# A change to a kernel

A Trainium2 kernel in raw Bass. Each change is traced through the code before it is run; then its result is given, and at the end why.

## The inputs

From the reference program:

~~~python
kernel_name = 'mk_sandwich_d1_jaxref_r4_3895c6'
_drawn_inputs = setup_inputs
def setup_inputs(seed: int=0):
    np.random.seed(seed)
    _w = jnp.asarray
    def _L0_attn_setup():
        import jax, jax.numpy as jnp
        import numpy as np
        import math
        B, S, D = (4, 512, 256)
        H = 16
        HD = D // H
        DL = 64
        LAMBDA_DECAY = 0.01
        key = jax.random.key(seed)
        ks = jax.random.split(key, 8)
        sc = lambda fan_in: 1.0 / math.sqrt(fan_in)
        return {'x': jax.random.normal(ks[0], (B, S, D), dtype=jnp.float32), 'W_q': jax.random.normal(ks[1], (D, D), dtype=jnp.float32) * sc(D), 'W_k': jax.random.normal(ks[2], (D, D), dtype=jnp.float32) * sc(D), 'W_v': jax.random.normal(ks[3], (D, D), dtype=jnp.float32) * sc(D), 'W_o': jax.random.normal(ks[4], (D, D), dtype=jnp.float32) * sc(D), 'W_down_kv': jax.random.normal(ks[5], (D, DL), dtype=jnp.float32) * sc(D), 'W_up_k': jax.random.normal(ks[6], (DL, D), dtype=jnp.float32) * sc(DL), 'W_up_v': jax.random.normal(ks[7], (DL, D), dtype=jnp.float32) * sc(DL)}
    _L0_attn_in = _L0_attn_setup()
    def _L0_ffn_setup():
        import jax, jax.numpy as jnp
        import numpy as np
        HIDDEN = 256
        N_ROUTED = 16
        N_SHARED = 2
        TOP_K = 2
        MID_R = HIDDEN // 4
        MID_S = HIDDEN // 2
        key = jax.random.key(seed)
        ks = jax.random.split(key, 8)
        s = 0.02
        return {'x': jax.random.normal(ks[0], (2, 256, HIDDEN), dtype=jnp.float32), 'router_w': jax.random.normal(ks[1], (HIDDEN, N_ROUTED), dtype=jnp.float32) * s, 'wg_r': jax.random.normal(ks[2], (N_ROUTED, HIDDEN, MID_R), dtype=jnp.float32) * s, 'wu_r': jax.random.normal(ks[3], (N_ROUTED, HIDDEN, MID_R), dtype=jnp.float32) * s, 'wd_r': jax.random.normal(ks[4], (N_ROUTED, MID_R, HIDDEN), dtype=jnp.float32) * s, 'wg_s': jax.random.normal(ks[5], (N_SHARED, HIDDEN, MID_S), dtype=jnp.float32) * s, 'wu_s': jax.random.normal(ks[6], (N_SHARED, HIDDEN, MID_S), dtype=jnp.float32) * s, 'wd_s': jax.random.normal(ks[7], (N_SHARED, MID_S, HIDDEN), dtype=jnp.float32) * s}
    _L0_ffn_in = _L0_ffn_setup()
    _d = {'L0_attn_x': _L0_attn_in['x'], 'L0_attn_W_q': _L0_attn_in['W_q'], 'L0_attn_W_k': _L0_attn_in['W_k'], 'L0_attn_W_v': _L0_attn_in['W_v'], 'L0_attn_W_o': _L0_attn_in['W_o'], 'L0_attn_W_down_kv': _L0_attn_in['W_down_kv'], 'L0_attn_W_up_k': _L0_attn_in['W_up_k'], 'L0_attn_W_up_v': _L0_attn_in['W_up_v'], 'L0_ffn_router_w': _L0_ffn_in['router_w'], 'L0_ffn_wg_r': _L0_ffn_in['wg_r'], 'L0_ffn_wu_r': _L0_ffn_in['wu_r'], 'L0_ffn_wd_r': _L0_ffn_in['wd_r'], 'L0_ffn_wg_s': _L0_ffn_in['wg_s'], 'L0_ffn_wu_s': _L0_ffn_in['wu_s'], 'L0_ffn_wd_s': _L0_ffn_in['wd_s']}
    _x0 = _d['L0_attn_x']
    _d['L0_attn_x'] = jax.random.normal(jax.random.fold_in(jax.random.key(seed), 1), (2, 2048, 256), dtype=_x0.dtype)
    del _x0
    return _d
def setup_inputs(seed=0):
    import zlib
    import numpy as np
    out = dict(_drawn_inputs(seed))
    spreads = {}
    factors = {}
    for name, (base, spread) in spreads.items():
        noise = np.random.default_rng([zlib.crc32(name.encode()), seed]).standard_normal(out[name].shape)
        drawn = base * np.exp(spread * noise) if base else spread * noise
        out[name] = jnp.asarray(drawn.astype(out[name].dtype))
    for name, factor in factors.items():
        out[name] = (out[name] * factor).astype(out[name].dtype)
    return out
~~~

## The kernel

This version passes the check below. Parts that the changes do not touch are left out, as marked.

~~~python
import numpy as np
import concourse.bass as bass
from concourse import mybir
from contextlib import ExitStack
F32 = mybir.dt.float32
U32 = mybir.dt.uint32
I32 = mybir.dt.int32
BF16 = mybir.dt.bfloat16
ALU = mybir.AluOpType
ACT = mybir.ActivationFunctionType
AX = mybir.AxisListType
P = 128
B, S, D = 2, 2048, 256
T = B * S
H, HD = 16, 16
LAT = 64
DECAY = 0.01
KD = D // P
STRIP = 32
KT = S // P
CH = 512
QC = S // CH
CT = CH // P
NB = T // CH
NE, MR = 16, 64
NSH, MS = 2, 128
HT = (NSH * MS + NE * MR) // P
EPT = P // MR
# ... lines 29 to 34 stand in the diff
    with ctx:
        sb = lambda n, s, d=F32: ctx.enter_context(nc.sbuf_tensor(n, s, d))
        sem = lambda n: ctx.enter_context(nc.semaphore(n))
        ident = sb("ident", [P, P])
        small = sb("small", [P, 1152])
        xT = sb("xT", [P, KD, T])
        V_all = sb("V_all", [P, B * H, KT, HD])
        decay = sb("decay", [P, 2, S])
        w_qk = sb("w_qk", [P, 2, KD, D])
        w_unit = sb("w_unit", [P, 2, KD, P])
        stack = sb("stack", [P, 2, 4, S], BF16)
        part = sb("part", [P, 2, 2, 3, CH], BF16)
        work = sb("work", [P, 13312])
        ps = ctx.enter_context(nc.psum_tensor("ps", [P, 8, CH], F32))
        dram = lambda n, s: nc.dram_tensor(n, s, F32, kind="Internal").ap()
        attn_dram = dram("attn_dram", [T, D])
        parts_dram = nc.dram_tensor("parts_dram", [4, 3, B * H, HD, S], BF16, kind="Internal").ap()
        common = dict(nc=nc, io=io, sb=sb, sem=sem, ident=ident, xT=xT, V_all=V_all, decay=decay, small=small,
                      w_qk=w_qk, w_unit=w_unit, stack=stack, part=part, work=work, ps=ps,
                      attn_dram=attn_dram, parts_dram=parts_dram)
        prologue(**common)
        attention(**common)
        router(**common)
        experts(**common)
def carve(t, at, *shape):
    n = int(np.prod(shape))
    v = t[:, at:at + n]
    names = "abcd"[:len(shape)]
# ... lines 63 to 69 stand in the diff
    w_kv = carve(work, 1536, KD, D)
    w_kvT = carve(work, 2048, KD, D)
    w_dn = carve(work, 2560, KD, LAT)
    w_uk = carve(work, 2688, D)
    w_uv = carve(work, 2944, D)
    w_cT = carve(work, 3200, D)
    w_veff = carve(work, 3456, KD, D)
    xin = carve(work, 4096, 4, CT, D)
    xn = carve(work, 8192, 2, CT, D)
    bn = carve(small, 0, NB, CT, 6)
    mv = carve(small, 192, NB, CT, 2)
# ... lines 81 to 92 stand in the diff
    with nc.Block() as block:
        @block.sync
        def _(sp):
            sp.dma_start(ident[:, :], io["c_ident"]).then_inc(ident_in, 16)
            for dst, name in ((w_k, "L0_attn_W_k"), (w_v, "L0_attn_W_v"), (w_dn, "L0_attn_W_down_kv"), (w_q, "L0_attn_W_q")):
# ... lines 98 to 129 stand in the diff
            for n in range(NB):
                dve.wait_ge(x_in[n % 4], 16 * (n // 4 + 1))
                for j in range(CT):
                    i = nc.vector.bn_stats(bn[:, n, j], xin[:, n % 4, j])
                i.then_inc(stats, 1)
                dve.wait_ge(stats, n + 1)
                for j in range(CT):
# ... lines 137 to 150 stand in the diff
            pe.wait_ge(kv_sum, 1)
            for k in range(KD):
                for i in range(KD):
                    m = nc.tensor.transpose(ps[:, 0, k * D + i * P:k * D + (i + 1) * P], w_kv[:, i, k * P:(k + 1) * P], ident[:, :])
            m.then_inc(kvT_ps, 1)
            pe.wait_ge(kvT_sb, 1)
            for k in range(KD):
                m = nc.tensor.matmul(ps[0:LAT, 1, 0:D], w_dn[:, k], w_kvT[:, k], start=k == 0, stop=k == KD - 1)
            m.then_inc(cT_ps, 1)
            pe.wait_ge(cT_sb, 1)
            for bank, up in ((2, w_uk), (3, w_uv)):
# ... lines 162 to 168 stand in the diff
                for k in range(KD):
# ... lines 170 to 194 stand in the diff
                for i in range(2):
                    act.wait_ge(v_ps, 2 * n + i + 1)
                    b, kt = divmod(n * CT + 2 * i, KT)
                    for j in range(2):
                        v = nc.scalar.copy(V_all[:, b * H:(b + 1) * H, kt + j], ps[:, 6 + i, j * D:(j + 1) * D].rearrange("p (h d) -> p h d", h=H))
                    v.then_inc(v_sb, 1)
def attention(nc, io, sb, sem, ident, xT, V_all, decay, small, w_qk, w_unit, stack, part, work, ps, attn_dram, parts_dram, **_):
    probs = carve(work, 0, 3, S)
    diag_s = carve(work, 6144, 2, S)
# ... lines 204 to 206 left out
    split = carve(work, 12288, 2, CH)
# ... lines 208 to 215 left out
    mrow3 = carve(small, 736, 3 * P // 2).bitcast(BF16).rearrange("p (i q) -> p i q", i=3)
    bound = carve(small, 928, 2)
    bound_new = carve(small, 930, 2)
    bound_all = carve(small, 932, 2)
    after_bd = carve(small, 934, 1)
    flags = carve(small, 936, B * H // 2 + 1).bitcast(I32)
    QL, QU, KL, KU = range(4)
    ACC = 6
    names = ("vg w proj_ps proj_free prep_link prep_sb sc_ps exp_done pv_done o_sb oT_ps rden_sb att_sb d_ps d_sb "
# ... lines 225 to 231 stand in the diff
    HALF = S // 2
    NHALF = 2 * NSTEP
    NPAIR = B * H // 2
    PPU = P // HD // 2
    ROWS = 6 * HD
    SCALE = 1.0 / D ** 0.5
    chunk = lambda c: slice(c * CH, (c + 1) * CH)
    def guarded(eng, slot, body, counts):
        eng.wait_ge(cst_in, 2 * 16)
# ... lines 241 to 267 left out
    def pairs(eng, pair):
        pair(0, True, True, False)
        with eng.Fori(1, NPAIR - PPU) as it:
            pair(it, True, False, False)
        with eng.Fori(NPAIR - PPU, NPAIR - 1) as it:
            pair(it, False, False, False)
        pair(NPAIR - 1, False, False, True)
    with nc.Block() as block:
        @block.sync
# ... lines 277 to 294 stand in the diff
                sp.dma_start(dst[bass.ds(it // (H // 2), 1), bass.ds(it % (H // 2), 1)].rearrange("b u p t d -> p (b u t) d"), att).then_inc(s_["att_out"], 16)
            def shift_rows(m, par):
                wait(sp, "mx_link", 4 * (m + 1))
                for q in (QL, QU):
# ... lines 299 to 311 stand in the diff
                    n = it * 2 + par
                    end = last and par
                    if not end:
# ... lines 315 to 327 stand in the diff
            store_att(NPAIR - 1)
            wait(sp, "att_out", 16 * NPAIR)
        @block.gpsimd
        def _(pool):
            prime(pool, "dg", "bd_all", "vg", "w", "att_out", "stk0", "stk1", "out0", "out1", "mx_rows")
            def values(m, par):
# ... lines 334 to 340 stand in the diff
            pool.wait_ge(vg_set, 2)
            values(0, 0)
            def bounds(slot):
                wait(pool, "bd", slot + 1)
                nc.gpsimd.tensor_tensor(after_bd, bound[:, 0:1], bound[:, 1:2], ALU.mult)
                nc.gpsimd.partition_all_reduce(bound_all, bound, P, bass.bass_isa.ReduceOp.max).then_inc(s_["bd_all"], 1)
            def place_diagonal(n, par, kt):
# ... lines 348 to 350 left out
                at = slice(kt * P, (kt + 1) * P)
                nc.gpsimd.tensor_tensor(probs[:, probs_of(par, kt), at], diag_s[:, par, at], ones, ALU.mult).then_inc(s_["dg"], 1)
            nc.gpsimd.memset(ones, 1.0).then_inc(vg_set, 1)
            pool.wait_ge(vg_set, 3)
            bounds(0)
            def pair(it, prep, first, last):
                for par in range(2):
                    n = it * 2 + par
# ... lines 359 to 365 stand in the diff
                            values(n + 1, 1 - par)
                        if kt == KT - 4 and par == 0:
                            bounds(it + 1)
            pairs(pool, pair)
        @block.vector
        def _(dve):
            prime(dve, *"proj_free prep_link prep_sb o_sb rden_sb att_sb d_sb mx_mul mx_red mx_all mx_neg mx_link mx_part z_add bd bd_link flag".split())
            def prepare(c, which, k, bank):
                at = slice(c * CH, (c + 1) * CH) if isinstance(c, int) else bass.ds(c * CH, CH)
                pt = part[:, which]
                wait(dve, "prep_sb", k)
                wait(dve, "proj_ps", k + 1)
                wait(dve, f"out{which}", k // 2 * 32)
                nc.vector.tensor_tensor(split[:, 0], ps[:, bank], decay[:, which, at], ALU.mult)
                nc.vector.tensor_tensor(split[:, 1], ps[:, bank], decay[:, 1 - which, at], ALU.mult)
                nc.vector.tensor_reduce(bound_new[:, which:which + 1], ps[:, bank], AX.X, ALU.max, apply_absolute_value=True).then_inc(s_["proj_free"], 1)
                wait(dve, "proj_free", k + 1)
                nc.vector.tensor_tensor(bound[:, which:which + 1], bound[:, which:which + 1], bound_new[:, which:which + 1], ALU.max)
                nc.vector.tensor_copy(pt[:, :, 0], split).then_inc(s_["prep_link"], 1)
                wait(dve, "prep_link", 3 * k + 1)
                nc.vector.tensor_tensor(split, split, pt[:, :, 0], ALU.subtract).then_inc(s_["prep_link"], 1)
                wait(dve, "prep_link", 3 * k + 2)
                nc.vector.tensor_copy(pt[:, :, 1], split).then_inc(s_["prep_link"], 1)
                wait(dve, "prep_link", 3 * k + 3)
                nc.vector.tensor_tensor(pt[:, :, 2], split, pt[:, :, 1], ALU.subtract).then_inc(s_["prep_sb"], 1)
            def set_flag(slot):
                wait(dve, "bd_all", slot + 1)
                nc.vector.tensor_tensor(bound_new[:, 0:1], bound_all[:, 0:1], bound_all[:, 1:2], ALU.mult).then_inc(s_["bd_link"], 1)
                wait(dve, "bd_link", slot + 1)
                at = flags[:, slot:slot + 1] if isinstance(slot, int) else flags[:, bass.ds(slot, 1)]
                nc.vector.tensor_scalar(at, bound_new[:, 0:1], SAFE, None, ALU.is_gt).then_inc(s_["flag"], 1)
            def normalise(m, par):
                wait(dve, "pv_done", (m + 1) * NSTEP)
                nc.vector.tensor_copy(O_sb, ps[:, ACC + par]).then_inc(s_["o_sb"], 1)
                wait(dve, "oT_ps", m + 1)
                oT = ps[:, ACC + par].rearrange("p (j c d) -> p j c d", j=CT, c=QC)
                nc.vector.reciprocal(rden, oT[:, :, :, HD]).then_inc(s_["rden_sb"], 1)
                wait(dve, "rden_sb", m + 1)
                if par == 0:
                    wait(dve, "att_out", m // 2 * 16)
                dst = att[:, :, par * HD:(par + 1) * HD].rearrange("p (c j) d -> p j c d", c=QC)
                nc.vector.tensor_tensor(dst, oT[:, :, :, 0:HD], rden.unsqueeze(3).to_broadcast([P, CT, QC, HD]),
                                        ALU.mult).then_inc(s_["att_sb"], 1)
            def diagonals(m, par, bank):
                if not isinstance(m, int) or m > 1:
                    wait(dve, "dg", (m - 1) * KT)
                for c in range(QC):
                    wait(dve, "d_ps", m * QC + c + 1)
                    nc.vector.tensor_tensor(diag_s[:, par, chunk(c)].rearrange("p (j m) -> p j m", m=P),
                                            ps[:, bank].rearrange("p (j m) -> p j m", m=P),
                                            dmask.unsqueeze(1).to_broadcast([P, CT, P]), ALU.mult).then_inc(s_["d_sb"], 1)
            def maxima(m, par, bank):
                for t in range(KT):
                    for kc in range(QC):
                        wait(dve, "mx_ps", m * (KT * QC) + t * QC + kc + 1)
                        if kc == t // CT:
                            blk = ps[:, bank, t % CT * P:(t % CT + 1) * P]
                            nc.vector.tensor_tensor(blk, blk, dmaskT, ALU.mult).then_inc(s_["mx_mul"], 1)
                            wait(dve, "mx_mul", m * KT + t + 1)
                        nc.vector.tensor_reduce(mpart[:, t, kc:kc + 1], ps[:, bank], AX.X, ALU.max).then_inc(s_["mx_red"], 1)
                wait(dve, "mx_red", (m + 1) * (KT * QC))
                nc.vector.tensor_reduce(mneg[:, 0:KT], mpart, AX.X, ALU.max).then_inc(s_["mx_all"], 1)
                wait(dve, "mx_all", m + 1)
                nc.vector.tensor_scalar(mneg[:, 0:KT], mneg[:, 0:KT], -1.0, None, ALU.mult).then_inc(s_["mx_neg"], 1)
# ... lines 430 to 436 left out
                wait(dve, "mx_link", 4 * m + 2)
                nc.vector.tensor_tensor(mleft[0:KT], mrow[0:KT], mrow3[0:KT, 0], ALU.subtract).then_inc(s_["mx_link"], 1)
                wait(dve, "mx_link", 4 * m + 3)
                nc.vector.tensor_copy(mrow3[0:KT, 1], mleft[0:KT]).then_inc(s_["mx_part"], 1)
                wait(dve, "mx_part", m + 1)
                nc.vector.tensor_tensor(mrow3[0:KT, 2], mleft[0:KT], mrow3[0:KT, 1], ALU.subtract).then_inc(s_["mx_link"], 1)
# ... lines 443 to 459 stand in the diff
            diagonals(0, 0, ACC + 1)
            guarded(dve, 0, lambda: maxima(0, 0, ACC + 1), counts)
            def pair(it, prep, first, last):
                for par in range(2):
                    n = it * 2 + par
                    idle = ACC + 1 - par
                    if not (first and par == 0):
# ... lines 467 to 475 stand in the diff
                    if not (last and par):
                        diagonals(n + 1, 1 - par, idle)
                        guarded(dve, it + par, lambda: maxima(n + 1, 1 - par, idle), counts)
            pairs(dve, pair)
            normalise(B * H - 1, 1)
        @block.tensor
        def _(pe):
            prime(pe, *"proj_ps sc_ps pv_done oT_ps d_ps mx_ps mxT_ps z_ps".split())
            def project(at, which, bank):
                for k in range(KD):
                    m = nc.tensor.matmul(ps[:, bank], w_unit[:, which, k], xT[:, k, at:at + CH] if isinstance(at, int) else xT[:, k, bass.ds(at, CH)],
                                         start=k == 0, stop=k == KD - 1)
                m.then_inc(s_["proj_ps"], 1)
# ... lines 489 to 502 left out
            def transposes(m, par):
                wait(pe, "o_sb", m + 1)
                for j in range(CT):
                    i = nc.tensor.transpose(ps[:, ACC + par, j * P:(j + 1) * P], O_sb[:, j * P:(j + 1) * P], ident[:, :])
                i.then_inc(s_["oT_ps"], 1)
# ... lines 508 to 513 left out
            def maxima(m, par, bank):
                for t in range(KT):
                    for kc in range(QC):
# ... lines 517 to 520 left out
                        for a, z, q, k in ((lo, mid, QL, KL), (mid, hi, QU, KU)):
                            if a < z:
                                i = nc.tensor.matmul(ps[:, bank, a - lo:z - lo], stack[0:ROWS, par, q, t * P:(t + 1) * P],
                                                     stack[0:ROWS, par, k, a:z], start=True, stop=True)
                        i.then_inc(s_["mx_ps"], 1)
                wait(pe, "mx_neg", m + 1)
                nc.tensor.transpose(ps[:, bank, 0:P], mneg, ident[:, :]).then_inc(s_["mxT_ps"], 1)
                wait(pe, "mx_link", 4 * m + 1)
                wait(pe, "mx_rows", (m + 1) * (6 * 16))
                for c in range(QC):
                    if c:
# ... lines 532 to 550 stand in the diff
                for par in range(2):
                    n = it * 2 + par
                    idle = ACC + 1 - par
                    end = last and par
                    wait(pe, "vg", n + 1)
                    for s in range(NSTEP):
                        scores(par, n, s, 0)
                        if s >= 2:
                            products(par, n, s - 2)
                        elif not (first and par == 0):
                            products(1 - par, n - 1, NSTEP - 2 + s)
                        scores(par, n, s, 1)
                        if s == 2 and not (first and par == 0):
                            transposes(n - 1, 1 - par)
# ... lines 565 to 585 stand in the diff
                    if not end:
                        wait(pe, "d_sb", (n + 2) * QC)
                        guarded(pe, it + par, lambda: maxima(n + 1, 1 - par, idle), counts)
            pairs(pe, pair)
            for s in (NSTEP - 2, NSTEP - 1):
                products(1, B * H - 1, s)
            transposes(B * H - 1, 1)
        @block.scalar
        def _(act):
            prime(act, "exp_done", "dexp")
            def pair(it, prep, first, last):
                for par in range(2):
# ... lines 598 to 600 left out
                    nc.scalar.activation(diag_s[:, par], diag_s[:, par], ACT.Exp, scale=SCALE).then_inc(s_["dexp"], 1)
                    for s in range(NSTEP):
                        for half in range(2):
# ... lines 604 to 606 left out
                            src = ps[:, half_of(s, half):half_of(s, half) + 2].rearrange("p a b -> p (a b)")
# ... lines 608 to 618 left out
def router(nc, io, sem, ident, xT, V_all, decay, small, w_qk, w_unit, stack, part, work, ps, attn_dram, **_):
# ... lines 620 to 626 left out
    xn = carve(work, 6144, CT, D)
# ... lines 628 to 636 left out
    mhalf, neg_mean, shift2 = carve(small, 80, CT), carve(small, 84, CT), carve(small, 88, CT)
# ... lines 638 to 648 left out
    s_ = {n: sem("r_" + n) for n in names}
    wait = lambda eng, name, v: eng.wait_ge(s_[name], v + PRIME)
    prime = lambda eng, *ns: [eng.sem_inc(s_[n], PRIME) for n in ns]
    a_in, xr_in, c_in = [sem(f"a_in{i}") for i in range(2)], [sem(f"xr_in{i}") for i in range(2)], sem("c_in")
    aT_ps, y_ps, dve_c, ve1, rs1, x1_sb, ve2, rs2, sh2, xn_sb = (sem(n) for n in (
        "aT_ps", "y_ps", "dve_c", "ve1", "rs1", "x1_sb", "ve2", "rs2", "sh2", "xn_sb"))
    top_c, lsub_sb, ex_sb, comb_sb, comb_ps, comb_out, pool_set = (sem(n) for n in (
        "top_c", "lsub_sb", "ex_sb", "comb_sb", "comb_ps", "comb_out", "pool_set"))
    ffn_in = sem("ffn_in")
# ... lines 658 to 673 left out
    with nc.Block() as block:
        @block.sync
        def _(sp):
            sp.dma_start(at_in[:, 0], a_dram[:, 0]).then_inc(a_in[0], 16)
            sp.dma_start(w_o, io["L0_attn_W_o"].rearrange("(k p) n -> p k n", p=P)).then_inc(c_in, 16)
            sp.dma_start(x_in[:, 0], x_dram[:, 0]).then_inc(xr_in[0], 16)
            sp.dma_start(at_in[:, 1], a_dram[:, 1]).then_inc(a_in[1], 16)
            sp.dma_start(w_r, io["L0_ffn_router_w"].rearrange("(k p) n -> p k n", p=P)).then_inc(c_in, 16)
            sp.dma_start(iota, io["c_iota"]).then_inc(c_in, 16)
            sp.dma_start(sel_f, io["c_sel"]).then_inc(c_in, 16)
            sp.dma_start(x_in[:, 1], x_dram[:, 1]).then_inc(xr_in[1], 16)
            rows = lambda w: w.rearrange("(k p) m -> p k m", p=P)
            def reload(n, par):
                sp.wait_ge(aT_ps, n + 1)
                sp.dma_start(at_in[:, par], a_dram[:, bass.ds(n + 2, 1)].rearrange("p o j d -> p (o j) d")).then_inc(a_in[par], 16)
                sp.wait_ge(x1_sb, n + 1)
                sp.dma_start(x_in[:, par], x_dram[:, bass.ds(n + 2, 1)].rearrange("p o j d -> p (o j) d")).then_inc(xr_in[par], 16)
            def expert_weights(i, first, count):
                r, s = ("L0_ffn_wg_r", "L0_ffn_wu_r")[i], ("L0_ffn_wg_s", "L0_ffn_wu_s")[i]
                for e in range(first, first + count):
                    if e < NSH:
                        dst, src = w_up[:, i, :, e], io[s][e]
                    else:
                        e -= NSH
                        dst, src = w_up[:, i, :, NSH + e // EPT, (e % EPT) * MR:(e % EPT + 1) * MR], io[r][e]
                    sp.dma_start(dst, rows(src)).then_inc(ffn_in, 16)
# ... lines 700 to 710 left out
            sp.dma_start(w_dn[:, 0:NSH], io["L0_ffn_wd_s"].rearrange("e m d -> m e d")).then_inc(ffn_in, 16)
            sp.dma_start(w_dn[:, NSH:], io["L0_ffn_wd_r"].rearrange("(h e) m d -> (e m) h d", e=EPT)).then_inc(ffn_in, 16)
            sp.wait_ge(ffn_in, 16 * (2 * NW + 2))
        @block.gpsimd
        def _(pool):
            nc.gpsimd.memset(mhalf, -0.5).then_inc(pool_set, 1)
            nc.gpsimd.tensor_copy(ident_b, ident[:, :]).then_inc(pool_set, 1)
            pool.wait_ge(pool_set, 2)
            def body(n, par, i):
                pool.wait_ge(ve1, n + 1)
                nc.gpsimd.tensor_tensor(rstd1, var1, mhalf, ALU.pow).then_inc(rs1, 1)
                pool.wait_ge(ve2, n + 1)
                nc.gpsimd.tensor_tensor(rstd2, var2, mhalf, ALU.pow).then_inc(rs2, 1)
                pool.wait_ge(rs2, n + 1)
                nc.gpsimd.tensor_tensor(shift2, neg_mean, rstd2, ALU.mult).then_inc(sh2, 1)
# ... lines 726 to 729 left out
        def _(dve):
# ... lines 731 to 770 left out
            done = [0]
            def step(ins):
                done[0] += 1
                ins.then_inc(top_c, 1)
                dve.wait_ge(top_c, done[0])
            bc = lambda v, w: v.unsqueeze(2).to_broadcast([P, NT, w])
            dve.wait_ge(c_in, 4 * 16)
            wait(dve, "lg_sb", NB)
            step(nc.vector.tensor_reduce(lmax, lg, AX.X, ALU.max))
            nc.vector.tensor_tensor(lg, lg, bc(lmax, NE), ALU.subtract).then_inc(lsub_sb, 1)
# ... lines 781 to 801 left out
            nc.vector.tensor_tensor(comb3[:, :, 2 * NE:], comb, comb3[:, :, NE:2 * NE], ALU.subtract).then_inc(comb_sb, 1)
            for n in range(0, NB, 2):
                dve.wait_ge(comb_ps, n + 1)
                nc.vector.tensor_copy(combT[:, n * CH:(n + 1) * CH], ps[0:3 * NE, n]).then_inc(comb_out, 1)
        @block.tensor
        def _(pe):
# ... lines 808 to 816 left out
            def project(n, par):
                wait(pe, "aT_sb", 2 * n + 2)
                wait(pe, "y_used", n - 1)
                for j in range(CT):
                    for k in range(KD):
                        m = nc.tensor.matmul(y_of(par, j), aT[:, k, j * P:(j + 1) * P], w_o[:, k], start=k == 0, stop=k == KD - 1)
                m.then_inc(y_ps, 1)
# ... lines 824 to 854 left out
            wait(pe, "lg_sb", NB)
# ... lines 856 to 860 left out
        def _(act):
# ... lines 862 to 874 left out
            def copy_normed(n):
                wait(act, "x2_ps", n + 1)
                wait(act, "lg_ps", n)
                for k in range(KD):
                    nc.scalar.copy(x2s[:, k], ps[:, 6 + k])
                    nc.scalar.copy(xT[:, k, rows_of(n)], ps[:, 6 + k]).then_inc(s_["x2_sb"], 1)
# ... lines 881 to 895 left out
            for n in range(1, NB, 2):
                act.wait_ge(comb_ps, n + 1)
                nc.scalar.copy(combT[:, n * CH:(n + 1) * CH], ps[0:3 * NE, n]).then_inc(comb_out, 1)
# ... lines 899 to 904 left out
def experts(nc, io, sem, xT, V_all, decay, small, w_unit, part, stack, work, ps, **_):
# ... lines 906 to 914 left out
    mv = carve(small, 32, CT, 2)
    ve = carve(small, 48, CT)
    rs = carve(small, 56, CT)
    mhalf = carve(small, 64, CT)
    g_ps, u_ps, c_ps, gate_sb, hu_sb, h_sb, dn_ps = (sem(n) for n in (
        "g_ps", "u_ps", "c_ps", "gate_sb", "hu_sb", "h_sb", "dn_ps"))
    fchain, fve, frs, fzn, fres, half3 = (sem(n) for n in ("fchain", "fve", "frs", "fzn", "fres", "half3"))
    out_done = [sem(f"out_done{i}") for i in range(2)]
# ... lines 923 to 928 left out
    with nc.Block() as block:
        @block.sync
        def _(sp):
            def body(n, par, i):
                sp.wait_ge(fres, n + 1)
                sp.dma_start(out_dram[:, bass.ds(n, 1)].rearrange("p o j d -> p (o j) d"), res[:, par]).then_inc(out_done[par], 16)
            loop(sp, body)
            for par in range(2):
                sp.wait_ge(out_done[par], 16 * NB // 2 + PRIME)
        @block.gpsimd
        def _(pool):
            for par in range(2):
                pool.sem_inc(out_done[par], PRIME)
            nc.gpsimd.memset(mhalf, -0.5).then_inc(half3, 1)
            pool.wait_ge(half3, 1)
            def body(n, par, i):
                pool.wait_ge(fve, n + 1)
                nc.gpsimd.tensor_tensor(rs, ve, mhalf, ALU.pow).then_inc(frs, 1)
            loop(pool, body)
        @block.scalar
        def _(act):
# ... lines 950 to 960 left out
        def _(pe):
            pe.sem_inc(dn_ps, PRIME)
            def body(n, par, i):
                for h in range(HT):
# ... lines 965 to 981 left out
                    if h >= NSH:
                        e = h - NSH
                        nc.tensor.matmul(ps[:, 4 + h % 2], sel[:, e], combT[:, bass.ds(n * CH, CH)], start=True, stop=True).then_inc(c_ps, 1)
# ... lines 985 to 994 left out
        def _(dve):
            for own in (hu_sb, h_sb, fzn):
                dve.sem_inc(own, PRIME)
            def body(n, par, i):
                dve.wait_ge(dn_ps, n + PRIME)
                for h in range(HT):
                    dve.wait_ge(u_ps, n * HT + h + 1)
                    dve.wait_ge(gate_sb, n * HT + h + 1 + PRIME)
                    nc.vector.tensor_tensor(hid[:, par, h], gate[:, h % 2], ps[:, 2 + h % 2], ALU.mult).then_inc(hu_sb, 1)
                    if h >= NSH:
                        dve.wait_ge(c_ps, n * NR + h - NSH + 1)
                        dve.wait_ge(hu_sb, n * HT + h + 1 + PRIME)
                        nc.vector.tensor_tensor(hid[:, par, h], hid[:, par, h], ps[:, 4 + h % 2], ALU.mult).then_inc(h_sb, 1)
# ... lines 1008 to 1018 left out
                nc.vector.tensor_tensor(ve, ve, mv[:, :, 1], ALU.add).then_inc(fve, 1)
# ... lines 1020 to 1030 left out
def constants():
    t = np.arange(S, dtype=np.float64) - S // 2
    decay = np.exp(np.array([-DECAY, DECAY])[:, None, None] * np.broadcast_to(t, (STRIP, S)))
# ... lines 1034 to 1038 left out
    out = {"c_ident": np.eye(P), "c_decay": decay, "c_diag": np.stack([diag, diag.T]), "c_sel": np.tile(sel, (3, 1, 1)),
           "c_iota": np.tile(np.arange(NE), (P, 1))}
    return {k: np.ascontiguousarray(v, dtype=np.float32) for k, v in out.items()}
def kernel(**inputs):
# ... lines 1043 to 1047 left out
    arrays, io = {}, {}
    for name, a in [(n, _np.ascontiguousarray(inputs[n])) for n in _INS] + list(constants().items()):
        arrays[f"in_{name}"] = a
        io[name] = nc.dram_tensor(f"in_{name}", a.shape, _mybir.dt.from_np(a.dtype), kind="ExternalInput").ap()
    io["out"] = nc.dram_tensor("out_0", (B, S, D), _mybir.dt.float32, kind="ExternalOutput").ap()
# ... lines 1053 to 1055 left out
~~~

## The check

Each version is built for the chip and then run in the instruction-level simulator with its race detector on. The run must end, and the outputs must be finite and agree with the reference within bounds. A version can fail by a data race, a semaphore race, a deadlock, NaN or inf, wrong values, a read of memory that it has not written, or a refusal by the build. The simulator fills memory that was never written with NaN and refuses most reads of bytes that still belong to an earlier tile.

## Change 1, to the kernel above

~~~diff
--- before.py
+++ after.py
@@ -29,6 +29,9 @@
 LN_EPS = 1e-5
 TOP_EPS = 1e-9
 SAFE = 60.0
+STACK_ROWS = 6 * HD
+STACK_DMAS = 24
+BF16_ONES = float(np.array([0x3F803F80], np.uint32).view(np.float32)[0])
 PRIME = 2
 def emit(nc, io):
     ctx = ExitStack()
@@ -63,7 +66,18 @@
     if len(shape) > 1:
         v = v.rearrange(f"p ({' '.join(names)}) -> p {' '.join(names)}", **{k: s for k, s in zip(names[1:], shape[1:])})
     return v
-def prologue(nc, io, sem, ident, xT, V_all, decay, small, w_qk, work, ps, **_):
+def chunk_at(c):
+    return slice(c * CH, (c + 1) * CH) if isinstance(c, int) else bass.ds(c * CH, CH)
+def store_parts(sp, parts_dram, part, rows, cols, which, done):
+    for a in range(2):
+        dst = parts_dram[2 * which + a].rearrange("i h d s -> i (h d) s")[:, rows, cols]
+        sp.dma_start(dst.rearrange("i r s -> r i s"), part[:, which, a]).then_inc(done, 16)
+def load_stack(sp, stack, parts_dram, m, par, done):
+    for kind in range(4):
+        for row, pt in enumerate((0, 0, 0, 1, 1, 2) if kind < 2 else (0, 1, 2, 0, 1, 0)):
+            src = parts_dram[kind, pt, bass.ds(m, 1)].rearrange("o d s -> (o d) s")
+            sp.dma_start(stack[row * HD:(row + 1) * HD, par, kind, :], src).then_inc(done, 16)
+def prologue(nc, io, sem, ident, xT, V_all, decay, small, w_qk, w_unit, stack, part, work, ps, parts_dram, **_):
     w_k = carve(work, 0, KD, D)
     w_v = carve(work, 512, KD, D)
     w_q = carve(work, 1024, KD, D)
@@ -81,12 +95,20 @@
     ve = carve(small, 256, NB, CT)
     rs = carve(small, 288, NB, CT)
     mhalf = carve(small, 320, CT)
+    neg_mean = carve(small, 324, NB, CT)
+    shift = carve(small, 356, NB, CT)
+    bound = carve(small, 928, 2)
+    bound_new = carve(small, 930, 2)
+    split = carve(work, 12288, 2, CH)
     ident_in, w_in, dec_in = sem("ident_in"), sem("w_in"), sem("dec_in")
     dec_ones = sem("dec_ones")
     x_in = [sem(f"x_in{i}") for i in range(4)]
     kv_sum, kvT_ps, kvT_sb = sem("kv_sum"), sem("kvT_ps"), sem("kvT_sb")
     cT_ps, cT_sb, eff_ps, eff_sb = sem("cT_ps"), sem("cT_sb"), sem("eff_ps"), sem("eff_sb")
     stats, aggr, var_eps, rstd, xn_ready = sem("stats"), sem("aggr"), sem("var_eps"), sem("rstd"), sem("xn_ready")
+    proj_ps, proj_free, prep_link, prep_sb, w_set, bound_set, rows_set, shift_c, stack_in = (sem("p_" + n) for n in (
+        "proj_ps", "proj_free", "prep_link", "prep_sb", "w_set", "bound_set", "rows_set", "shift_c", "stack_in"))
+    parts_out = [sem(f"p_out{i}") for i in range(2)]
     half_set, xT_ps, xT_sb, v_ps, v_sb = sem("half_set"), sem("xT_ps"), sem("xT_sb"), sem("v_ps"), sem("v_sb")
     x_dram = io["L0_attn_x"].rearrange("b s d -> (b s) d").rearrange("(n j p) d -> n p j d", j=CT, p=P)
     rows = lambda w: w.rearrange("(k p) n -> p k n", p=P)
@@ -98,32 +120,71 @@
                 sp.dma_start(dst, rows(io[name])).then_inc(w_in, 16)
             sp.dma_start(w_uk[0:LAT], io["L0_attn_W_up_k"]).then_inc(w_in, 16)
             sp.dma_start(w_uv[0:LAT], io["L0_attn_W_up_v"]).then_inc(w_in, 16)
-            for n in range(NB):
+            def load_block(n):
                 if n >= 4:
                     sp.wait_ge(xn_ready, n - 3)
                 sp.dma_start(xin[:, n % 4], x_dram[n]).then_inc(x_in[n % 4], 16)
+            for n in range(4):
+                load_block(n)
             for r in range(P // STRIP):
                 for sign in range(2):
                     sp.dma_start(decay[STRIP * r:STRIP * (r + 1), sign, :], io["c_decay"][sign]).then_inc(dec_in, 16)
+            for n in range(4, NB):
+                load_block(n)
+            for k in range(2 * QC):
+                sp.wait_ge(prep_sb, k + 1)
+                c, which = divmod(k, 2)
+                store_parts(sp, parts_dram, part, slice(0, P), chunk_at(c), which, parts_out[which])
+            for which in range(2):
+                sp.wait_ge(parts_out[which], 2 * 16 * QC)
+            load_stack(sp, stack, parts_dram, 0, 0, stack_in)
             sp.wait_ge(w_in, 6 * 16)
-            sp.wait_ge(dec_in, 8 * 16)
+            sp.wait_ge(stack_in, 16 * STACK_DMAS)
         @block.gpsimd
         def _(pool):
             nc.gpsimd.memset(mhalf, -0.5).then_inc(half_set, 1)
             pool.wait_ge(half_set, 1)
             for n in range(NB):
                 pool.wait_ge(var_eps, n + 1)
-                nc.gpsimd.tensor_tensor(rs[:, n], ve[:, n], mhalf, ALU.pow).then_inc(rstd, 1)
+                nc.gpsimd.tensor_tensor(rs[:, n], ve[:, n], mhalf, ALU.pow).then_inc(shift_c, 1)
+                pool.wait_ge(shift_c, n + 1)
+                nc.gpsimd.tensor_tensor(shift[:, n], neg_mean[:, n], rs[:, n], ALU.mult).then_inc(rstd, 1)
+                if n == 1:
+                    pool.wait_ge(eff_sb, 1)
+                    nc.gpsimd.tensor_copy(w_unit[:, :, :, :], w_qk[:, :, :, 0:P]).then_inc(w_set, 1)
+                if n >= NB - 4:
+                    if n == NB - 4:
+                        pool.wait_ge(w_set, 1)
+                    pool.wait_ge(rstd, n + 1)
+                    par, kind, value = ((0, 0, 0.0), (0, 2, BF16_ONES), (1, 0, 0.0), (1, 2, BF16_ONES))[n - (NB - 4)]
+                    rows = stack[STACK_ROWS:P, par, kind:kind + 2, :].rearrange("p a s -> p (a s)").bitcast(F32)
+                    nc.gpsimd.memset(rows, value).then_inc(rows_set, 1)
+                    pool.wait_ge(rows_set, n - (NB - 4) + 1)
         @block.vector
         def _(dve):
-            def normalise(n):
-                dve.wait_ge(rstd, n + 1)
-                if n >= 2:
-                    dve.wait_ge(xT_ps, 2 * (n - 1))
-                for j in range(CT):
-                    i = nc.vector.tensor_scalar(xn[:, n % 2, j], xin[:, n % 4, j], mv[:, n, j, 0:1],
-                                                rs[:, n, j:j + 1], ALU.subtract, ALU.mult)
-                i.then_inc(xn_ready, 1)
+            def prepare(k):
+                c, which = divmod(k, 2)
+                pt = part[:, which]
+                src = ps[:, k % 4]
+                dve.wait_ge(proj_ps, k + 1)
+                if k >= 1:
+                    dve.wait_ge(prep_sb, k)
+                if k >= 2:
+                    dve.wait_ge(parts_out[which], 2 * 16 * (k // 2))
+                nc.vector.tensor_tensor(split[:, 0], src, decay[:, which, chunk_at(c)], ALU.mult)
+                nc.vector.tensor_tensor(split[:, 1], src, decay[:, 1 - which, chunk_at(c)], ALU.mult)
+                nc.vector.tensor_reduce(bound_new[:, which:which + 1], src, AX.X, ALU.max, apply_absolute_value=True).then_inc(proj_free, 1)
+                dve.wait_ge(proj_free, k + 1)
+                nc.vector.tensor_tensor(bound[:, which:which + 1], bound[:, which:which + 1], bound_new[:, which:which + 1], ALU.max)
+                nc.vector.tensor_copy(pt[:, :, 0], split).then_inc(prep_link, 1)
+                dve.wait_ge(prep_link, 3 * k + 1)
+                nc.vector.tensor_tensor(split, split, pt[:, :, 0], ALU.subtract).then_inc(prep_link, 1)
+                dve.wait_ge(prep_link, 3 * k + 2)
+                nc.vector.tensor_copy(pt[:, :, 1], split).then_inc(prep_link, 1)
+                dve.wait_ge(prep_link, 3 * k + 3)
+                nc.vector.tensor_tensor(pt[:, :, 2], split, pt[:, :, 1], ALU.subtract).then_inc(prep_sb, 1)
+            nc.vector.memset(bound, 0.0).then_inc(bound_set, 1)
+            dve.wait_ge(bound_set, 1)
             dve.wait_ge(w_in, 6 * 16)
             nc.vector.tensor_tensor(w_kv, w_k, w_v, ALU.add).then_inc(kv_sum, 1)
             nc.vector.tensor_copy(w_qk[:, 0], w_q)
@@ -137,14 +198,18 @@
                     i = nc.vector.bn_aggr(mv[:, n, j], bn[:, n, j])
                 i.then_inc(aggr, 1)
                 dve.wait_ge(aggr, n + 1)
+                nc.vector.tensor_scalar(neg_mean[:, n], mv[:, n, :, 0], -1.0, None, ALU.mult)
                 nc.vector.tensor_scalar(ve[:, n], mv[:, n, :, 1], LN_EPS, None, ALU.add).then_inc(var_eps, 1)
                 if n == 1:
                     dve.wait_ge(eff_ps, 1)
                     nc.vector.tensor_copy(w_qk[:, 1], ps[:, 2, :].rearrange("p (k n) -> p k n", k=KD))
                     nc.vector.tensor_copy(w_veff, ps[:, 3, :].rearrange("p (k n) -> p k n", k=KD)).then_inc(eff_sb, 1)
-                if n >= 1:
-                    normalise(n - 1)
-            normalise(NB - 1)
+                if n >= 3:
+                    if n == 3:
+                        dve.wait_ge(dec_in, 8 * 16)
+                    for k in range(2 * (n - 3), 2 * (n - 2)):
+                        if k < 2 * QC:
+                            prepare(k)
         @block.tensor
         def _(pe):
             pe.wait_ge(ident_in, 16)
@@ -162,7 +227,7 @@
                 for k in range(KD):
                     m = nc.tensor.matmul(ps[:, bank, k * D:(k + 1) * D], w_cT[0:LAT, k * P:(k + 1) * P], up[0:LAT], start=True, stop=True)
             m.then_inc(eff_ps, 1)
-            for n in range(NB):
+            def transposes(n):
                 pe.wait_ge(xn_ready, n + 1)
                 if n >= 1:
                     pe.wait_ge(xT_sb, 2 * n)
@@ -170,25 +235,49 @@
                     for j in range(CT):
                         m = nc.tensor.transpose(ps[:, 4 + k, j * P:(j + 1) * P], xn[:, n % 2, j, k * P:(k + 1) * P], ident[:, :])
                     m.then_inc(xT_ps, 1)
+            transposes(0)
+            for n in range(NB):
                 if n == 0:
                     pe.wait_ge(eff_sb, 1)
                 pe.wait_ge(xT_sb, 2 * n + 2)
                 for j in range(CT):
                     if j % 2 == 0 and n >= 1:
                         pe.wait_ge(v_sb, 2 * (n - 1) + j // 2 + 1)
+                    if j == 2 and n < NB - 1:
+                        transposes(n + 1)
                     for k in range(KD):
                         at = (n * CT + j) * P
                         m = nc.tensor.matmul(ps[:, 6 + j // 2, (j % 2) * D:(j % 2 + 1) * D], xT[:, k, at:at + P],
                                              w_veff[:, k], start=k == 0, stop=k == KD - 1)
                     if j % 2:
                         m.then_inc(v_ps, 1)
+                if n < QC:
+                    for which in range(2):
+                        i = 2 * n + which
+                        if i == 0:
+                            pe.wait_ge(w_set, 1)
+                        if i >= 4:
+                            pe.wait_ge(proj_free, i - 3)
+                        for k in range(KD):
+                            m = nc.tensor.matmul(ps[:, i % 4], w_unit[:, which, k], xT[:, k, n * CH:(n + 1) * CH], start=k == 0, stop=k == KD - 1)
+                        m.then_inc(proj_ps, 1)
         @block.scalar
         def _(act):
             act.wait_ge(kvT_ps, 1)
             nc.scalar.copy(w_kvT, ps[:, 0, :].rearrange("p (k n) -> p k n", k=KD)).then_inc(kvT_sb, 1)
             act.wait_ge(cT_ps, 1)
             nc.scalar.copy(w_cT[0:LAT], ps[0:LAT, 1, 0:D]).then_inc(cT_sb, 1)
+            def normalise(n):
+                act.wait_ge(rstd, n + 1)
+                if n >= 2:
+                    act.wait_ge(xT_ps, 2 * (n - 1))
+                for j in range(CT):
+                    i = nc.scalar.activation(xn[:, n % 2, j], xin[:, n % 4, j], ACT.Identity, bias=shift[:, n, j:j + 1], scale=rs[:, n, j:j + 1])
+                i.then_inc(xn_ready, 1)
+            normalise(0)
             for n in range(NB):
+                if n < NB - 1:
+                    normalise(n + 1)
                 for k in range(KD):
                     act.wait_ge(xT_ps, 2 * n + k + 1)
                     nc.scalar.copy(xT[:, k, n * CH:(n + 1) * CH], ps[:, 4 + k, :]).then_inc(xT_sb, 1)
@@ -225,7 +314,7 @@
              "mx_ps mx_mul mx_red mx_all mx_neg mxT_ps mx_link mx_part mx_rows z_ps z_add bd bd_link bd_all flag dg dexp").split()
     s_ = {n: sem("a_" + n) for n in names}
     s_.update(att_out=sem("a_att_out"), stk0=sem("a_stk0"), stk1=sem("a_stk1"), out0=sem("a_out0"), out1=sem("a_out1"))
-    cst_in, vg_set, stack_set, mneg_set = sem("cst_in"), sem("vg_set"), sem("stack_set"), sem("mneg_set")
+    cst_in, vg_set, mneg_set = sem("cst_in"), sem("vg_set"), sem("mneg_set")
     wait = lambda eng, name, v: eng.wait_ge(s_[name], v + PRIME)
     prime = lambda eng, *ns: [eng.sem_inc(s_[n], PRIME) for n in ns]
     NSTEP = KT
@@ -277,18 +366,6 @@
         def _(sp):
             sp.dma_start(dmask, io["c_diag"][0]).then_inc(cst_in, 16)
             sp.dma_start(dmaskT, io["c_diag"][1]).then_inc(cst_in, 16)
-            def load_stack(m, par):
-                for kind in range(4):
-                    for row, pt in enumerate((0, 0, 0, 1, 1, 2) if kind in (QL, QU) else (0, 1, 2, 0, 1, 0)):
-                        src = parts_dram[kind, pt, bass.ds(m, 1)].rearrange("o d s -> (o d) s")
-                        sp.dma_start(stack[row * HD:(row + 1) * HD, par, kind, :], src).then_inc(s_[f"stk{par}"], 16)
-            def store_parts(unit, c, which, k):
-                wait(sp, "prep_sb", k + 1)
-                for a in range(2):
-                    kind = 2 * which + a
-                    dst = parts_dram[kind].rearrange("i h d s -> i (h d) s")
-                    dst = dst[:, bass.ds(unit * P, P), bass.ds(c * CH, CH)].rearrange("i r s -> r i s")
-                    sp.dma_start(dst, part[:, which, a]).then_inc(s_[f"out{which}"], 16)
             def store_att(it):
                 wait(sp, "att_sb", 2 * it + 2)
                 dst = attn_dram.rearrange("(b t p) (u d) -> b u p t d", b=B, p=P, d=2 * HD)
@@ -299,13 +376,6 @@
                     for i in range(3):
                         dst = stack[ROWS + i:ROWS + i + 1, par, q, :].rearrange("a (t p) -> a t p", p=P)
                         sp.dma_start(dst, mrow3[0:KT, i, :]).then_inc(s_["mx_rows"], 16)
-            for c in range(QC):
-                for which in range(2):
-                    store_parts(0, c, which, 2 * c + which)
-            for which in range(2):
-                wait(sp, f"out{which}", 32 * QC)
-            sp.wait_ge(stack_set, 4)
-            load_stack(0, 0)
             guarded(sp, 0, lambda: shift_rows(0, 0), {"mx_rows": 6 * 16})
             def pair(it, prep, first, last):
                 for par in range(2):
@@ -315,13 +385,14 @@
                         wait(sp, "sc_ps", n * NHALF)
                         if not first:
                             for which in range(2):
-                                wait(sp, f"out{which}", ((it + par) // PPU + 1) * (32 * QC))
-                        load_stack(n + 1, 1 - par)
+                                wait(sp, f"out{which}", (it + par) // PPU * (32 * QC))
+                        load_stack(sp, stack, parts_dram, n + 1, 1 - par, s_[f"stk{1 - par}"])
                     if par == 0 and not first:
                         store_att(it - 1)
                     if par == 0 and prep:
                         for which in range(2):
-                            store_parts(it // PPU + 1, it % PPU, which, 2 * QC + 2 * it + which)
+                            wait(sp, "prep_sb", 2 * it + which + 1)
+                            store_parts(sp, parts_dram, part, bass.ds((it // PPU + 1) * P, P), chunk_at(it % PPU), which, s_[f"out{which}"])
                     if not end:
                         guarded(sp, it + par, lambda: shift_rows(n + 1, 1 - par), {"mx_rows": 6 * 16})
             pairs(sp, pair)
@@ -334,7 +405,6 @@
                 nc.gpsimd.tensor_copy(Vg[:, par, :, 0:HD], V_all[:, bass.ds(m, 1)].rearrange("p o k d -> p (o k) d")).then_inc(s_["vg"], 1)
             def weights(half):
                 nc.gpsimd.tensor_copy(w_unit[:, :, :, :], w_qk[:, :, :, bass.ds(half * P, P)]).then_inc(s_["w"], 1)
-            weights(0)
             nc.gpsimd.memset(Vg, 0.0).then_inc(vg_set, 1)
             pool.wait_ge(vg_set, 1)
             nc.gpsimd.memset(Vg.rearrange("p a k c -> p (a k) c")[:, :, HD:HD + 1], 1.0).then_inc(vg_set, 1)
@@ -359,7 +429,7 @@
                     for kt in range(KT):
                         place_diagonal(n, par, kt)
                         if kt == 0 and par == 0 and prep:
-                            wait(pool, "proj_ps", 2 * QC + 2 * it)
+                            wait(pool, "proj_ps", 2 * it)
                             weights((it // PPU + 1) % KD)
                         if kt == 3 and not (last and par):
                             wait(pool, "pv_done", n * NSTEP)
@@ -443,17 +513,9 @@
                 for c in range(QC):
                     wait(dve, "z_ps", m * QC + c + 1)
                     nc.vector.tensor_tensor(diag_s[:, par, chunk(c)], diag_s[:, par, chunk(c)], ps[:, bank], ALU.add).then_inc(s_["z_add"], 1)
-            for par in range(2):
-                nc.vector.memset(stack[ROWS:P, par, QL:QU + 1, :], 0.0).then_inc(stack_set, 1)
-                nc.vector.memset(stack[ROWS:P, par, KL:KU + 1, :], 1.0).then_inc(stack_set, 1)
-            nc.vector.memset(bound, 0.0)
             nc.vector.memset(mneg, 0.0).then_inc(mneg_set, 1)
             dve.wait_ge(mneg_set, 1)
             dve.wait_ge(cst_in, 2 * 16)
-            for c in range(QC):
-                for which in range(2):
-                    prepare(c, which, 2 * c + which, ACC + 1)
-            wait(dve, "prep_sb", 2 * QC)
             dve.sem_inc(s_["bd"], 1)
             counts = {"mx_mul": KT, "mx_red": KT * QC, "mx_all": 1, "mx_neg": 1, "mx_link": 4, "mx_part": 1, "z_add": QC}
             set_flag(0)
@@ -467,9 +529,9 @@
                         normalise(n - 1, 1 - par)
                     if par == 0 and prep:
                         for which in range(2):
-                            prepare(it % PPU, which, 2 * QC + 2 * it + which, idle)
+                            prepare(it % PPU, which, 2 * it + which, idle)
                     if par == 0:
-                        wait(dve, "prep_sb", 2 * QC + 2 * it + 2 if prep else 2 * QC + 2 * (NPAIR - PPU))
+                        wait(dve, "prep_sb", 2 * it + 2 if prep else 2 * (NPAIR - PPU))
                         dve.sem_inc(s_["bd"], 1)
                     else:
                         set_flag(it + 1)
@@ -532,19 +594,11 @@
                         wait(pe, "z_add", m * QC + c)
                     nc.tensor.matmul(ps[:, bank], stack[ROWS:ROWS + 3, par, KL, 0:P], stack[ROWS:ROWS + 3, par, QL, chunk(c)],
                                      start=True, stop=True).then_inc(s_["z_ps"], 1)
-            wait(pe, "w", 1)
-            for k in range(2 * QC):
-                if k:
-                    wait(pe, "proj_free", k)
-                project(k // 2 * CH, k % 2, ACC + 1)
-            wait(pe, "proj_free", 2 * QC)
-            wait(pe, "stk0", 24 * 16)
             for c in range(QC):
                 if c:
                     wait(pe, "d_sb", c)
                 diagonal(0, 0, c, ACC + 1)
             wait(pe, "d_sb", QC)
-            pe.wait_ge(stack_set, 4)
             counts = {"mx_ps": KT * QC, "mxT_ps": 1, "z_ps": QC}
             guarded(pe, 0, lambda: maxima(0, 0, ACC + 1), counts)
             def pair(it, prep, first, last):
@@ -565,21 +619,21 @@
                         if par == 0 and prep:
                             at = ((it // PPU + 1) // KD) * S + (it % PPU) * CH
                             if s == 5:
-                                wait(pe, "w", it + 2)
+                                wait(pe, "w", it + 1)
                                 if not first:
                                     wait(pe, "att_sb", n)
                                 project(at, 0, idle)
                             if s == 8:
-                                wait(pe, "proj_free", 2 * QC + 2 * it + 1)
+                                wait(pe, "proj_free", 2 * it + 1)
                                 project(at, 1, idle)
                         if s >= NSTEP - QC - 1 and s < NSTEP - 1 and not end:
                             c = s - (NSTEP - QC - 1)
                             if c:
                                 wait(pe, "d_sb", (n + 1) * QC + c)
                             else:
-                                wait(pe, "stk" + str(1 - par), (it + 1 + par) * 384)
+                                wait(pe, "stk" + str(1 - par), (it + 1) * (16 * STACK_DMAS))
                                 if par == 0 and prep:
-                                    wait(pe, "proj_free", 2 * QC + 2 * it + 2)
+                                    wait(pe, "proj_free", 2 * it + 2)
                                 elif not (first and par == 0):
                                     wait(pe, "att_sb", n)
                             diagonal(n + 1, 1 - par, c, idle)
~~~

### Trace

1. Hunks in order.
- Constants `STACK_ROWS = 96`, `STACK_DMAS = 24`, `BF16_ONES` (two bf16 ones in one fp32 word).
- `chunk_at`, `store_parts`, `load_stack` become module functions; `prologue` gains `w_unit, stack, part, parts_dram`.
- New carves `neg_mean` (small 324..355), `shift` (356..387), `bound`, `bound_new`, `split`; nine `p_` semaphores, `parts_out[0..1]`.
- SP: decay loads move between x blocks 3 and 4; unit-0 stores and the first stack load move in. Pool: `shift`, copy to `w_unit`, four memsets of `stack[96:128]`. DVE: `normalise` leaves, `prepare` enters (banks 0..3).
- DVE loop: `neg_mean`; `prepare(k)` from n = 3.
- PE: `transposes(n)` as a function, `transposes(n + 1)` at j == 2, projections into `ps[:, i % 4]`.
- ACT: `normalise` by `Identity` with `bias=shift`, `scale=rs`, one block ahead.
- Attention: `stack_set`, `weights(0)`, stack and bound memsets, first prepares, projections, stores and load are removed; counts on `out*`, `prep_sb`, `proj_ps`, `proj_free`, `w`, `stk*` are rebased.

2. Carves. `mhalf` ends at 324; `neg_mean` and `shift` hold 8·4 = 32 floats each and end at 388. `xn` covers work 8192..10239, `split` 12288..13311 of 13312. No overlap.

3. New normalisation. (x − mean)·rs = x·rs + (−mean·rs), which is `scale`, `bias`. DVE writes `neg_mean[:, n]`, then the next instruction raises `var_eps`; Pool waits `var_eps, n + 1`, then `shift_c` between its two ops; ACT waits `rstd, n + 1`. Does ACT overwrite `xn[:, n % 2]` early? `xT_ps >= 2(n − 1)` means the transposes of n − 2 are done. `xin` reload waits `xn_ready, n − 3`, which follows `rstd`, hence `bn_stats`. Closed.

4. Deadlock in the prologue? NB = 8, QC = 4.
- PE `transposes(n + 1)` needs `xn_ready >= n + 2` and `xT_sb >= 2n + 2`; ACT issues `normalise(n + 1)` and the xT copies of n before the V copies of n. PE's wait `v_sb, 2(n − 1) + 2` at j = 2 is met by ACT trip n − 1, needing only PE trip n − 1.
- DVE trip n = 3 does `prepare(0), (1)`: `proj_ps >= 2`, from PE trip 0, which needs `w_set` (Pool n = 1, after `eff_sb` of DVE n = 1) and `rstd >= 2`. Trip 4: k = 2, 3 from PE trip 1, needing `rstd >= 3`. Trip 5: k = 4, 5 from PE trip 2, needing `proj_free >= 1, 2` (DVE trip 3). Trip 6: k = 6, 7 from PE trip 3, `proj_free >= 3, 4`, `rstd >= 5`. All earlier.
- `prepare(2)` in DVE trip 4 waits `parts_out[0] >= 32`. SP raises it in the store loop, which comes after `for n in range(4, NB): load_block(n)`. Does SP get there? `load_block(7)` waits `xn_ready >= 4`, i.e. ACT `normalise(3)`, issued at the top of ACT trip 2. That needs `rstd >= 4` (DVE trip 3, `var_eps` raised before `prepare`), and ACT trip 1 complete: `xT_ps >= 4`, `v_ps >= 4`, from PE trips 0 and 1, whose `transposes(2)` needs `xn_ready >= 3`. PE's projections i = 0..3 wait on no `proj_free`. None of this depends on DVE trip 4, so SP passes and stores k = 0 after `prep_sb >= 1`.
- `dec_in`: issued before any SP wait. No cycle.

5. PSUM banks 0..3. Is a projection written while set-up data is still read? Bank 0 is read by ACT before `kvT_sb`, bank 1 before `cT_sb`, both waited by PE. Banks 2, 3 are copied by DVE before `eff_sb`, waited at n == 0. Reuse: i = 4 writes bank 0 after `proj_free >= 1`, raised by the last of three DVE reads of k = 0; i = 7 writes bank 3 after `proj_free >= 4`. Banks 4, 5: `transposes(n + 1)` waits `xT_sb, 2n + 2`. Each projection fills 512 columns with `start=k == 0`; the inserted transposes fall between closed groups and in other banks.

6. `parts_out` counts. Each k gives two DMAs, 32. `prepare(k)` waits 32·(k // 2): k = 6 waits 96, all earlier stores of `which` 0; the next store is issued only after `prep_sb >= k + 1`, so no other increment fills the count. Final 128 = `2 * 16 * QC`, then 24 loads, 384 on `stack_in`, waited by SP before the block ends.

7. Pool memsets of `stack[96:128]`. The view covers kinds 0..1 or 2..3, contiguous 4096 bf16 = 2048 fp32, start partition 96, SBUF. Word 0x3F803F80 is a normal fp32 near 1.004 and holds two bf16 1.0. `load_stack` writes partitions 0..95 only: disjoint bytes. Between Pool instructions the Trainium skill, "GPSIMD Engine Reference", states that program order is no barrier across cores; waits `rstd, n + 1` and `rows_set` stand around each memset. All four (par, kind) pairs are written at n = 4..7.

8. `w_unit` copy: reads `w_qk[:, 0]` and `[:, 1]`, written by DVE instructions ahead of the one raising `eff_sb`; columns 0:128 equal `weights(0)`. `bound` is zeroed under `bound_set` and persists at small 928 into attention.

9. Removed waits in attention: `stack_set`, `w 1`, `proj_free` 1 to 8, `stk0 384`, `out*`, `prep_sb 8`. Their producers now lie in the previous block. Attention already read `xT`, `V_all`, `w_qk` of the prologue with no semaphore, so block end orders engines; DMAs are waited by SP (`parts_out`, `stack_in`, `w_in`), DVE (`dec_in`, `x_in`) and PE (`ident_in`).

10. Rebased counts. NPAIR = 16, PPU = 4, prep for it = 0..11.
- `prepare` k = 2it + which, 0..23: `prep_sb` ends at 24 = `2 * (NPAIR - PPU)`; `out{which}` waits `k // 2 * 32` = 32·it; `prep_link` 3k + 1 starts at 1.
- SP `out`: it = 3, par = 1 loads head 8, needs unit 1: 4 // 4·128 = 128, stores of it = 0..3. It = 11, par = 1: 384, the total.
- `stk`: par = 0 waits `stk1`, loaded once per trip: (it + 1)·384. par = 1 waits `stk0`, first raised at it = 0 for head 2: (it + 1)·384. Correct, and the register expression loses only `par`.
- `w`: trip it waits it + 1; Pool waits `proj_ps, 2 * it` before overwriting `w_unit`.
- First pair: `project(at, 0, idle)` at it = 0, bank 7, follows `d_sb >= QC` and the guarded block; PE's last wait there is `z_add >= 3`, unchanged by the diff and only on the guarded path.
- `bd` increment at 1 now has no `prep_sb` wait; `bound` is final from the prologue. The bodies of `guarded` and `scores` are left out.

11. Weighing. No fault follows from the printed lines. The riskiest new access is DVE's overwrite of `part[:, which]` against SP's stores, closed by `dve.wait_ge(parts_out[which], 2 * 16 * (k // 2))`, with the possible cycle through `load_block(7)` opened in step 4. Residual risk lies in the Pool memset from partition 96 and the unsynchronised `neg_mean` neighbours. The forecast is a pass.

Verdict before the run: it passes the check (chance of passing: 72 in 100).

### Result

The version passed the check.

## Why change 1 passed

A near version failed with a data race:

~~~text
RaceCondition: Serialization hazard (Pool instruction with Q7 core 6 writing SBUF partitions 96-111 then Pool instruction with Q7 core 0 writing SBUF partitions 96-111): the earlier instruction is Pool instruction #17 and engine Pool is only synchronized with Pool instructions through #16 when the current instruction issues; two Q7 cores both reading, or both writing, the same 16 SBUF partitions at the same time can corrupt data and hang the Pool engine (seen on trn2 hardware). Make the Pool engine wait for the earlier instruction's completion before it issues the current one.
Earlier instruction:
[cut]
~~~

From that version to this one:

~~~diff
--- before.py
+++ after.py
@@ -156,4 +156,5 @@
                     if n == NB - 4:
                         pool.wait_ge(w_set, 1)
+                    pool.wait_ge(rstd, n + 1)
                     par, kind, value = ((0, 0, 0.0), (0, 2, BF16_ONES), (1, 0, 0.0), (1, 2, BF16_ONES))[n - (NB - 4)]
                     rows = stack[STACK_ROWS:P, par, kind:kind + 2, :].rearrange("p a s -> p (a s)").bitcast(F32)
~~~

The most fragile place was the move of the `stack[STACK_ROWS:P]` fills from `nc.vector.memset` to `nc.gpsimd.memset`. Each fill covers partitions 96 to 127 and directly follows the 128-partition Pool write of `shift[:, n]`.

The deciding rule comes from the message: two Q7 cores must not both write, or both read, the same 16 partitions without a completion wait between the instructions. The rule goes by partition, so the separate bytes of `small` and `stack` do not help.

Without `pool.wait_ge(rstd, n + 1)`, the newest of its own instructions that Pool has waited for is the `rs` op, by `shift_c`; no wait covers the `shift` op after it (the `w_set` wait at `n == NB - 4` covers only the older `w_unit` copy). That fits "#17" against "through #16". The message is cut before naming the pair, but the `shift` write is the only Pool instruction between the `rs` op and the memset, and the added wait covers just that write, so the pair is the `shift` write (core 6) and the memset (core 0). The added wait completes `shift` first, and `rows_set` guards the next `rs` write. In the earlier kernel these fills ran on DVE, so no such pair existed.

The message says that the hazard was seen on trn2 hardware; no chip run of either version is shown.

The trace in hindsight. Step 7 decided it, naming the `rstd` and `rows_set` waits around each memset. It did not reach the message's two-writer rule, and step 11 ranked the `part` overwrite above this place.

False:
- Step 7, "near 1.004": 0x3F80 / 2^23 = 16256 / 8388608, so 1.0019.
- Step 4, "needing only PE trip n − 1": ACT trip n − 1 opens with `normalise(n)`, which also waits `rstd >= n + 1`. No cycle results.

Step 9 inferred the block-end ordering from the passing code. Step 10 rested on the left-out `guarded` and `scores`. The pass settles the partition-96 memset and the `neg_mean` doubt for the build and simulator only.

To carry over. When a partial-partition write such as a fill from partition 96 moves onto Pool, check that a wait or an explicit drain completes Pool's previous instruction in which a different Q7 core writes the same 16 partitions, and again before the next such one, even where the tensors differ.
